# A change to a kernel

A Trainium2 kernel in raw Bass. Each change is traced through the code before it is run; then its result is given, and at the end why.

## The inputs

The reference program's inputs, by name, type and shape:

~~~text
x: float32 [32, 100, 128]
ctx_1024: float32 [32, 1444, 128]
mask_BxS_bf1: bool [32, 100]
L0_xattn_W_q: float32 [128, 128]
L0_xattn_W_k: float32 [128, 128]
L0_xattn_W_v: float32 [128, 128]
L0_xattn_W_o: float32 [128, 128]
L0_ffn_gate_w: float32 [128, 8]
L0_ffn_w1: float32 [8, 128, 512]
L0_ffn_w2: float32 [8, 512, 128]
~~~

## The kernel

This version passes the check below. Parts that the changes do not touch are left out, as marked.

~~~python
from contextlib import ExitStack
import math
import numpy as np
import concourse.bass as bass
from concourse import mybir
F32 = mybir.dt.float32
F32R = mybir.dt.float32r
U8 = mybir.dt.uint8
U32 = mybir.dt.uint32
I32 = mybir.dt.int32
ALU = mybir.AluOpType
ACT = mybir.ActivationFunctionType
AX = mybir.AxisListType
P = 128
HEADS = 16
EPS = 1e-5
CLIP = 50.0
TOP = 2
def xattn_moe(nc, x, ctx, mask, W_q, W_k, W_v, W_o, gate_w, w1, w2, out):
    B, SQ, D = x.shape
    SK = ctx.shape[1]
    E, _, F = w1.shape
    DH = D // HEADS
    TILES = -(-SK // P)
    FULL = SK // P
    TAIL = SK - FULL * P
    GROUPS = 4
    HG = HEADS // GROUPS
    GQ = HG * SQ
# ... lines 30 to 42 stand in the diff
    KEYS = [cols.stop - cols.start for cols in KEY_COLS]
    SCALE = 1.0 / math.sqrt(DH)
# ... lines 45 to 48 left out
    QB = 4
    NQ = QB * SQ
    QSTEPS = B // QB
    DVE_NORMS = 4
    FC = F // P
    CAP = B * SQ
    ROW = D + 2
    TOKEN, HOME, WEIGHT = 0, D, D + 1
    NB = 8
    YCHUNKS = 8
    YB = B // YCHUNKS
    YPOOL = YB // 4
# ... lines 61 to 90 stand in the diff
        engine.sem_inc(told, 1)
    es = ExitStack()
    with es:
        def sb(name, shape, dt=F32):
            return es.enter_context(nc.sbuf_tensor(name, shape, dt))
        def ps(name, shape):
            return es.enter_context(nc.psum_tensor(name, shape, F32))
        def sem(name):
            return es.enter_context(nc.semaphore(name))
        ident = sb("ident", [P, P])
# ... lines 101 to 105 left out
        mask_rows = sb("mask_rows", [B, SQ])
        mask_f = sb("mask_f", [SQ, B])
        w_turned = sb("w_turned", [P, 4, P])
# ... lines 109 to 112 left out
        xT = xT_and_ctx[:, 0:B * SQ]
# ... lines 114 to 116 left out
        ctxT = sb("ctxT", [P, TILES * P])
        k_full = sb("k_full", [P, KSTEPS, KC * P])
        q_full = sb("q_full", [P, SQ])
        k_hi = sb("k_hi", [P, TILES * P], F32R)
        k_lo = sb("k_lo", [P, TILES * P], F32R)
# ... lines 122 to 131 stand in the diff
        attnT = sb("attnT", [P, SQ])
# ... lines 133 to 135 left out
        rows = sb("rows", [SQ, TOP, ROW])
        zT = sb("zT", [P, SQ])
        gate_sb = sb("gate_sb", [P, E])
        logits = sb("logits", [SQ, E])
# ... lines 140 to 149 left out
        chosen = sb("chosen", [SQ, E])
        place = sb("place", [SQ, E])
# ... lines 152 to 155 left out
        base = sb("base", [SQ, E])
        before = sb("before", [SQ, SQ])
        ones = sb("ones", [SQ, SQ])
# ... lines 159 to 179 left out
        tile_in = [values[:, n * ROW:(n + 1) * ROW] for n in range(NB)]
        tile_out = [ctx_nat[1][:, n, :] for n in range(NB)]
        tile_home = [sb(f"tile_home{n}", [P, 1], U32) for n in range(NB)]
# ... lines 183 to 195 stand in the diff
        ctx_turned = sem("ctx_turned")
        ctxT_ready = sem("ctxT_ready")
        keys_projected = sem("keys_projected")
        mask_cast = sem("mask_cast")
        mask_in_psum = sem("mask_in_psum")
        mask_ready = sem("mask_ready")
        cleared = sem("cleared")
        ident_ready = sem("ident_ready")
        o_cleared = sem("o_cleared")
# ... lines 205 to 212 left out
        xT_in_psum = sem("xT_in_psum")
        xT_ready = sem("xT_ready")
        q_spread = sem("q_spread")
        q_stack_cleared = sem("q_stack_cleared")
        q_hi_ready = sem("q_hi_ready")
# ... lines 218 to 224 stand in the diff
        k_stacked = [sem(f"k_stacked{k}") for k in range(KSTEPS)]
        scores_ready = sem("scores_ready")
        exp_ready = sem("exp_ready")
        probs_ready = sem("probs_ready")
        pv_done = sem("pv_done")
# ... lines 230 to 236 left out
        gate_loaded = sem("gate_loaded")
# ... lines 238 to 247 left out
        place_ready = sem("place_ready")
# ... lines 249 to 265 left out
        tileT_ready = sem("tileT_ready")
# ... lines 267 to 280 left out
        dve_passed = sem("dve_passed")
# ... lines 282 to 287 stand in the diff
                engine.wait_ge(y_loaded[c], 16 * TOP)
                arithmetic.tensor_tensor(x_all[:, cols, :], x_all[:, cols, :], y_all[0][:, cols, :], ALU.add
                                         ).then_inc(first_added, 1)
                engine.wait_ge(first_added, c + 1)
# ... lines 292 to 295 left out
        def _(sp):
            def load_ctx(b, p):
                sp.dma_start(ctx_nat[p][:, 0:FULL, :],
                             ctx[b, 0:FULL * P, :].rearrange("(p t) d -> p t d", t=FULL)
                             ).then_inc(ctx_loaded[p], 16)
                sp.dma_start(ctx_nat[p][0:TAIL, FULL, :], ctx[b, FULL * P:SK, :]
                             ).then_inc(ctx_loaded[p], 16)
            for n, w in enumerate((W_q, W_k, W_v, W_o)):
                sp.dma_start(w_nat[:, n, :], w).then_inc(w_loaded, 16)
# ... lines 305 to 310 left out
            sp.dma_start(gate_sb[:], gate_w).then_inc(gate_loaded, 16)
# ... lines 312 to 316 left out
            def stack_keys(p, b):
                for k in range(KSTEPS):
                    sp.wait_ge(k_split, KSTEPS * b + k + 1)
# ... lines 320 to 397 left out
        def _(pool):
# ... lines 399 to 457 left out
            def route(f):
# ... lines 459 to 461 left out
                for k in range(TOP):
                    nc.gpsimd.indirect_dma_start(
                        out=expert_rows[0:E * CAP, :], out_offset=bass.IndirectOffsetOnAxis(ap=row_atu[:, k:k + 1], axis=0),
                        in_=rows[:, k, :], in_offset=None).then_inc(rows_sent, 16)
# ... lines 466 to 492 left out
        def _(pe):
            def turn_ctx(into, p, k):
                for j in range(KC):
                    n = P if k * KC + j < FULL else TAIL
                    last = nc.tensor.transpose(into[:, j * P:j * P + n], ctx_nat[p][0:n, k * KC + j, :],
                                               ident[0:n, 0:n])
                return last
# ... lines 500 to 510 stand in the diff
                                            w_turned[:, WV, :], start=True, stop=True)
                return last
            def turn_tokens(into, r):
                pe.wait_ge(normed_ready, QB * (r + 1))
                for j in range(QB):
# ... lines 516 to 565 stand in the diff
                last.then_inc(scores_ready, 1)
# ... lines 567 to 600 stand in the diff
            pe.wait_ge(q_stacked, QD)
            pe.wait_ge(k_stacked[0], KD)
            score_chunk(0, 0)
            def attend(i, p, b, last_one):
                for c in range(CHUNKS):
                    if c + 1 < CHUNKS:
# ... lines 607 to 613 stand in the diff
                        pe.wait_ge(q_stacked, QD * (b + 2))
# ... lines 615 to 628 stand in the diff
                                pe.wait_ge(o_cleared, 1)
# ... lines 630 to 636 stand in the diff
            with pe.Fori(1, B // 2 - 1) as i:
                attend(i, 0, 2 * i, False)
                attend(i, 1, 2 * i + 1, False)
            attend(B // 2 - 1, 0, B - 2, False)
# ... lines 641 to 658 stand in the diff
                pe.wait_ge(w1_ready, t + 1)
# ... lines 660 to 666 stand in the diff
            def down(t, n):
                expert = pe.value_load(table[0:1, 0, bass.ds(t, 1)], min_val=0, max_val=E - 1)
                pe.wait_ge(hidden_ready, t + 1)
# ... lines 670 to 676 stand in the diff
            turn_tile(0, 0, 0)
            def tile(t, n, i):
                if not (isinstance(t, int) and t == NT - 1):
# ... lines 680 to 690 left out
        @block.scalar
# ... lines 692 to 726 stand in the diff
            for step, (name, k) in enumerate(ALONE):
# ... lines 728 to 749 stand in the diff
            attend(1)
            with act.Fori(1, B // 2 - 1) as i:
                attend(2 * i)
                attend(2 * i + 1)
# ... lines 754 to 772 stand in the diff
                if not (isinstance(t, int) and t == NT - 1):
# ... lines 774 to 780 left out
            tile(NT - 1, 0)
# ... lines 782 to 820 stand in the diff
                    dve.wait_ge(x_loaded[r], 16)
                for b in range(r * QB, (r + 1) * QB):
                    ins = nc.vector.bn_stats(stats[:, b, :], x_all[:, b, :])
                ins.then_inc(stats_ready, 1)
# ... lines 825 to 827 left out
                ins.then_inc(moments_ready, 1)
            def first_norm(r):
                dve.wait_ge(rstd_ready, r + 1)
                for j in range(QB):
                    b = r * QB + j
                    nc.vector.tensor_scalar(normed[r][:, j, :], x_all[:, b, :], moments[:, b, 0:1],
                                            rstd[:, b:b + 1], ALU.subtract, ALU.mult).then_inc(normed_ready, 1)
            dve.wait_ge(mask_loaded, 16)
            nc.vector.tensor_copy(mask_rows[:], mask_u8[:]).then_inc(mask_cast, 1)
# ... lines 837 to 842 left out
            for r in range(2, QSTEPS):
# ... lines 844 to 854 stand in the diff
            nc.vector.tensor_copy(first_row[:], base_i[0:1, :]).then_inc(ids_step, 1)
            nc.vector.tensor_copy(home[:], home_i[:]).then_inc(homes_next, 1)
            nc.vector.tensor_copy(tile_no[:], tile_i[:]).then_inc(ids_step, 1)
# ... lines 858 to 871 stand in the diff
                for h in range(2):
                    dst = attn[:].rearrange("q (g s h d) -> q s h g d", g=GROUPS, s=2, h=2)[:, :, h, :, :]
                    r = rden[:].rearrange("q (s h) g -> q s h g", s=2)[:, :, h, :]
# ... lines 875 to 891 stand in the diff
                carry_wait(dve, dve_passed)
                nc.vector.bn_aggr(moments1[:], stats1[:]).then_inc(moments1_ready, 1)
            def norm_tokens(f):
# ... lines 895 to 897 left out
                for k in range(TOP):
# ... lines 899 to 908 stand in the diff
                carry_wait(dve, dve_passed)
                nc.vector.max_index(top_at[:], top8[:], logits[:]).then_inc(top_at_ready, 1)
                nc.vector.tensor_tensor(gate_diff[:], top8[:, 1:2], top8[:, 0:1], ALU.subtract
                                        ).then_inc(gate_diff_ready, 1)
            def pick(f):
# ... lines 914 to 916 left out
                nc.vector.tensor_tensor(picks[:], expert_ids[:].unsqueeze(1).broadcast_to([SQ, TOP, E]),
                                        top_atf[:].unsqueeze(2).broadcast_to([SQ, TOP, E]), ALU.is_equal
# ... lines 919 to 933 stand in the diff
                dve.wait_ge(weight_ready, f + 1)
                nc.vector.tensor_tensor(rows[:, 1, WEIGHT:WEIGHT + 1], rows[:, 0, WEIGHT:WEIGHT + 1], gate_exp[:],
                                        ALU.mult).then_inc(weights_ready, 1)
                dve.wait_ge(place_of_ready, f + 1)
# ... lines 938 to 952 stand in the diff
                        take_sums(b - 1)
                    if c >= 1:
# ... lines 955 to 968 stand in the diff
# ... lines 969 to 974 left out
# ... lines 975 to 981 stand in the diff
                    pick(B - 1)
            step = 0
            def chain(ins):
                nonlocal step
# ... lines 986 to 992 stand in the diff
            chain(nc.vector.tensor_copy(tiles_of[:], tiles_s[:]))
            nc.vector.tensor_scalar(unused[:], tiles_of[:], -1.0, float(CAP // P), ALU.mult, ALU.add
# ... lines 995 to 1021 left out
            def take_home(t, n, i):
                dve.wait_ge(tile_loaded[n], 16 * (i + 1))
                if not isinstance(t, int) or t >= NB:
                    dve.wait_ge(y_sent[n], 16 * i)
# ... lines 1026 to 1032 stand in the diff
                if not (isinstance(t, int) and t == NT - 1):
# ... lines 1034 to 1068 left out
~~~

## The check

Each version is built for the chip and then run in the instruction-level simulator with its race detector on. The run must end, and the outputs must be finite and agree with the reference within bounds. A version can fail by a data race, a semaphore race, a deadlock, NaN or inf, wrong values, a read of memory that it has not written, or a refusal by the build. The simulator fills memory that was never written with NaN and refuses most reads of bytes that still belong to an earlier tile. The race detector takes semaphore waits and drains, with what follows from them, as order. Queue order serves between TensorE's matmuls and transposes, except in the row-tile case below; on another engine it does not order a compute instruction's write after an earlier compute instruction's read, whatever the distance. It also counts as data races, when nothing orders them, two engines on one PSUM bank and 32-partition quadrant, reads included; two matmuls from different row tiles of one tiling mode into one bank and quadrant; and two Pool instructions in which different Q7 cores both read or both write the same 16 partitions, the cores being counted from each operand's start partition. A wait on an engine's compute instruction covers its earlier compute instructions. Most reads of SBUF or PSUM bytes last written under another tensor's name are refused, padding included.

## Change 1, to the kernel above

~~~diff
--- before.py
+++ after.py
@@ -30,13 +30,14 @@
     PAIRS = HEADS // 2
     VW = 2 * DH + 1
     PQ = 2 * SQ
-    CB = 3
-    CHUNKS = TILES * GROUPS // CB
-    RING = 8
-    LAST_CHUNK = [(t * GROUPS + GROUPS - 1) // CB for t in range(TILES)]
+    UNITS = [3, 2, 3, 2, 3, 2, 3, 2, 2, 2] * 2
+    CHUNKS = len(UNITS)
+    FIRST_UNIT = [sum(UNITS[:c]) for c in range(CHUNKS)]
+    RING = CHUNKS // 2
+    RING_UNITS = FIRST_UNIT[RING]
+    SB0, SB1 = 3, 2
     HALVES = 2 * TILES
-    LAG = 2
-    HALF_AT = [4 * (h // 6) + LAG + (2, 2, 2, 4, 4, 4)[h % 6] for h in range(HALVES)]
+    HALF_AT = [5, 5, 6, 6, 8, 8] + [10] * 6 + [12, 15, 15, 15, 18, 18, 20, 20] + [22] * 4
     KC = 4
     KSTEPS = TILES // KC
     KEY_COLS = [slice(k * KC * P, min((k + 1) * KC * P, SK)) for k in range(KSTEPS)]
@@ -61,30 +62,37 @@
     NOWHERE = 1 << 20
     NT = (TOP * B * SQ + E * (P - 1)) // P
     assert (NT - 1) % NB == 0 and CAP % P == 0
-    assert CHUNKS == 16 and TILES == 12 and B % 2 == 0 and D == P
+    assert sum(UNITS) == TILES * GROUPS and 2 * RING_UNITS == TILES * GROUPS
+    assert max(UNITS[0::2]) <= SB0 and max(UNITS[1::2]) <= SB1
+    assert TILES == 12 and B % 2 == 0 and D == P
     PREPARE = [("query", 0)]
     for k in range(KSTEPS):
         PREPARE += [("turn", k), ("key", k)]
     PREPARE += [("value", k) for k in range(KSTEPS)]
     FINISH = [("heads", 0), ("queries", 0), ("project", 0), ("tokens", 0), ("gate", 0), ("rank", 0)]
-    STEPS = (PREPARE[1:7] + FINISH[:3] + PREPARE[:1] + PREPARE[7:8] + FINISH[3:5] + PREPARE[8:] + FINISH[5:])
+    STEPS = [("turn", 0), ("turn", 1), ("key", 0), ("key", 1), ("heads", 0), ("query", 0), ("queries", 0),
+             ("turn", 2), ("project", 0), ("key", 2), ("value", 0), ("tokens", 0), ("gate", 0), ("value", 1),
+             ("value", 2), ("rank", 0)]
+    STEP_AT = [0, 1, 2, 4, 4, 5, 8, 8, 9, 10, 12, 12, 13, 14, 17, 19]
     IN_LAST = [s in FINISH for s in STEPS]
     ALONE = PREPARE[7:9] + [("first query", n) for n in range(2)] + PREPARE[9:]
     FIRST_STEPS = [s if s in PREPARE else ("norm", QSTEPS - len(FINISH) + FINISH.index(s)) for s in STEPS]
-    assert len(STEPS) == CHUNKS and QSTEPS - len(FINISH) == 2
-    PROJECTED, GATED = STEPS.index(("project", 0)), STEPS.index(("gate", 0))
-    def scratch_step(b, c):
-        if isinstance(b, int) and b == B - 1:
-            c = sum(IN_LAST[:c])
-        return len(STEPS) * b + len(ALONE) + c
+    assert len(STEPS) == len(STEP_AT) and len(STEPS) % 2 == 0 and QSTEPS - len(FINISH) == 2
+    PROJECTED, GATED = [STEP_AT[STEPS.index((name, 0))] for name in ("project", "gate")]
+    def scratch_step(b, n):
+        return len(STEPS) * b + len(ALONE) + n
+    def scratch_use(b, n):
+        use = len(ALONE) + n
+        return use % 2, len(STEPS) // 2 * b + use // 2
     def planned(b, c):
-        if isinstance(b, int) and b == 0:
-            return FIRST_STEPS[c]
-        if isinstance(b, int) and b == B - 1 and not IN_LAST[c]:
-            return None, 0
-        return STEPS[c]
-    def last_tile(c):
-        return (c * CB + CB - 1) // GROUPS
+        first = isinstance(b, int) and b == 0
+        last = isinstance(b, int) and b == B - 1
+        steps = [n for n in range(len(STEPS)) if STEP_AT[n] == c and (not last or IN_LAST[n])]
+        return [((FIRST_STEPS if first else STEPS)[n], sum(IN_LAST[:n]) if last else n) for n in steps]
+    def chunk_of(unit):
+        return max(c for c in range(CHUNKS) if FIRST_UNIT[c] <= unit)
+    def last_tile_under(c):
+        return (FIRST_UNIT[c] + UNITS[c] - 1 - RING_UNITS) // GROUPS
     def later(b, least=1):
         return not isinstance(b, int) or b >= least
     def carry_wait(engine, told):
@@ -122,10 +130,10 @@
         k_stack = [sb(f"k_stack{p}", [P, GROUPS, TILES * P], F32R) for p in range(2)]
         v_both = sb("v_both", [P, 2, TILES, PAIRS, VW])
         v_ones = [v_both[:, p, :, :, :] for p in range(2)]
-        probs = sb("probs", [P, RING, CB, GQ])
-        first_normed = probs[0:SQ, 0, :, :].rearrange("q m c -> q (m c)")[:, 0:2 * QB * D].rearrange(
+        probs = sb("probs", [P, RING_UNITS, GQ])
+        first_normed = probs[0:SQ, 0:3, :].rearrange("q m c -> q (m c)")[:, 0:2 * QB * D].rearrange(
             "q (n j d) -> q n j d", n=2, j=QB)
-        w_nat = probs[:, 1, :, :].rearrange("p m c -> p (m c)")[:, 0:4 * P].rearrange("p (n c) -> p n c", n=4)
+        w_nat = probs[:, 3:5, :].rearrange("p m c -> p (m c)")[:, 0:4 * P].rearrange("p (n c) -> p n c", n=4)
         o_raw = sb("o_raw", [P, GQ])
         rden = sb("rden", [SQ, 4, GROUPS])
         attn = sb("attn", [SQ, D])
@@ -183,13 +191,16 @@
         w1_tile = ctxT[:, 0:2 * F].rearrange("p (n f) -> p n f", n=2)
         tileT = ctxT[:, 2 * F:2 * F + 2 * P].rearrange("p (n r) -> p n r", n=2)
         hiddenT = k_full[:, 0:2, :].rearrange("p n (c r) -> p n c r", c=FC)
-        y_all = [probs[0:SQ].rearrange("p r m q -> p (r m q)")[:, 0:B * D].rearrange("q (b d) -> q b d", b=B),
+        y_all = [probs[0:SQ].rearrange("p u q -> p (u q)")[:, 0:B * D].rearrange("q (b d) -> q b d", b=B),
                  xT_and_ctx[0:SQ, 0:E * F].rearrange("q (b d) -> q b d", b=B)]
         expert_rows = nc.dram_tensor("expert_rows", [E * CAP + P, ROW], F32, kind="Internal").ap()
         outputs = nc.dram_tensor("expert_outputs", [TOP * B * SQ, D], F32, kind="Internal").ap()
-        scores = ps("scores", [P, 2, CB, 512])
+        scores = ps("scores", [P, SB0 + SB1, 512])
         o_sum = ps("o_sum", [P, 512])
-        scratch = ps("scratch", [P, 512])
+        scratch = ps("scratch", [P, 2, 512])
+        hidden_in = [scores[:, n, :] for n in range(2)]
+        y_in = [scores[:, 2 + n, 0:D] for n in range(2)]
+        turned_in = [scores[:, 4, 0:P], scratch[:, 0, 0:P]]
         x_loaded = [sem(f"x_loaded{h}") for h in range(2)]
         w_loaded = sem("w_loaded")
         mask_loaded = sem("mask_loaded")
@@ -218,7 +229,7 @@
         q_stacked = sem("q_stacked")
         ctx_loaded = [sem(f"ctx_loaded{p}") for p in range(2)]
         scratch_filled = sem("scratch_filled")
-        scratch_emptied = sem("scratch_emptied")
+        scratch_emptied = [sem(f"scratch_emptied{n}") for n in range(2)]
         k_hi_ready = sem("k_hi_ready")
         k_split = sem("k_split")
         q_split = sem("q_split")
@@ -282,6 +293,17 @@
         pool_passed = sem("pool_passed")
         sp_passed = sem("sp_passed")
         WQ, WK, WV, WO = range(4)
+        FIRST_KEYS_IN = (3, 4, 2)
+        def score_banks(c):
+            first = SB0 * (c % 2)
+            return scores[:, first:first + UNITS[c], 0:GQ]
+        def probs_of(c):
+            first = FIRST_UNIT[c] % RING_UNITS
+            return probs[:, first:first + UNITS[c], :]
+        def all_emptied(engine, b, n):
+            for late in range(2):
+                bank, use = scratch_use(b, n - 1 - late)
+                engine.wait_ge(scratch_emptied[bank], use + 1)
         def add_outputs(engine, arithmetic, start, stop, first_added, both_added):
             for c in range(YCHUNKS):
                 cols = slice(c * YB + start, c * YB + stop)
@@ -500,11 +522,11 @@
             def project_k(into, k):
                 return nc.tensor.matmul(into[:, 0:KEYS[k]], w_turned[:, WK, :], ctxT[:, KEY_COLS[k]],
                                         start=True, stop=True)
-            def project_q(b):
+            def project_q(scratch, b):
                 cols = slice(b * SQ, (b + 1) * SQ) if isinstance(b, int) else bass.ds(b * SQ, SQ)
                 last = nc.tensor.matmul(scratch[:, 0:SQ], w_turned[:, WQ, :], xT[:, cols], start=True, stop=True)
                 return last
-            def project_v(k):
+            def project_v(scratch, k):
                 for j in range(KC):
                     t = k * KC + j
                     last = nc.tensor.matmul(scratch[:, j * P:(j + 1) * P], ctxT[:, t * P:(t + 1) * P],
@@ -516,50 +538,52 @@
                     last = nc.tensor.transpose(into[:, j * SQ:(j + 1) * SQ], normed[r][:, j, :],
                                                ident[0:SQ, 0:SQ])
                 return last
-            def into_scratch(name, k, p, b, f, step):
-                if not (isinstance(step, int) and step == 0):
-                    pe.wait_ge(scratch_emptied, step)
+            def into_scratch(name, k, p, b, f, at):
+                bank, use = at
+                if not (isinstance(use, int) and use == 0):
+                    pe.wait_ge(scratch_emptied[bank], use)
+                into = scratch[:, bank, :]
                 if name == "norm":
-                    last = turn_tokens(scratch, k)
+                    last = turn_tokens(into, k)
                 elif name == "first query":
-                    last = project_q(k)
+                    last = project_q(into, k)
                 elif name == "query":
-                    last = project_q(B - 1 if isinstance(b, int) and b + 1 == B else b + 1)
+                    last = project_q(into, B - 1 if isinstance(b, int) and b + 1 == B else b + 1)
                 elif name == "turn":
-                    last = turn_ctx(scratch, p, k)
+                    last = turn_ctx(into, p, k)
                 elif name == "key":
-                    last = project_k(scratch, k)
+                    last = project_k(into, k)
                 elif name == "value":
-                    last = project_v(k)
+                    last = project_v(into, k)
                 elif name == "heads":
                     pe.wait_ge(o_taken, f + 1)
                     for n in range(4):
-                        last = nc.tensor.transpose(scratch[0:SQ, n * P:(n + 1) * P],
+                        last = nc.tensor.transpose(into[0:SQ, n * P:(n + 1) * P],
                                                    o_raw[:, n * SQ:(n + 1) * SQ], ident[:])
                 elif name == "queries":
-                    last = nc.tensor.transpose(scratch[:, 0:SQ], attn[:], ident[0:SQ, 0:SQ])
+                    last = nc.tensor.transpose(into[:, 0:SQ], attn[:], ident[0:SQ, 0:SQ])
                 elif name == "project":
-                    last = nc.tensor.matmul(scratch[0:SQ, 0:D], attnT[:], w_turned[:, WO, :],
+                    last = nc.tensor.matmul(into[0:SQ, 0:D], attnT[:], w_turned[:, WO, :],
                                             start=True, stop=True)
                 elif name == "tokens":
                     pe.wait_ge(rows_ready, f + 1)
-                    last = nc.tensor.transpose(scratch[:, 0:SQ], rows[:, 0, TOKEN:D], ident[0:SQ, 0:SQ])
+                    last = nc.tensor.transpose(into[:, 0:SQ], rows[:, 0, TOKEN:D], ident[0:SQ, 0:SQ])
                 elif name == "gate":
                     if isinstance(f, int) and f == 0:
                         pe.wait_ge(gate_loaded, 16)
-                    last = nc.tensor.matmul(scratch[0:SQ, 0:E], zT[:], gate_sb[:], start=True, stop=True)
+                    last = nc.tensor.matmul(into[0:SQ, 0:E], zT[:], gate_sb[:], start=True, stop=True)
                 else:
                     pe.wait_ge(chosen_ready, f + 1)
                     if isinstance(f, int) and f == 0:
                         pe.wait_ge(before_step, 2)
                         pe.wait_ge(rows_ones_ready, 1)
-                    nc.tensor.matmul(scratch[0:SQ, 0:E], before[:], chosen[:], start=True, stop=True)
-                    last = nc.tensor.matmul(scratch[0:SQ, E:2 * E], ones[:], chosen[:], start=True, stop=True)
+                    nc.tensor.matmul(into[0:SQ, 0:E], before[:], chosen[:], start=True, stop=True)
+                    last = nc.tensor.matmul(into[0:SQ, E:2 * E], ones[:], chosen[:], start=True, stop=True)
                 last.then_inc(scratch_filled, 1)
             def score_chunk(p, c):
-                for m in range(CB):
-                    t, g = divmod(c * CB + m, GROUPS)
-                    last = nc.tensor.matmul(scores[:, c % 2, m, 0:GQ],
+                for m in range(UNITS[c]):
+                    t, g = divmod(FIRST_UNIT[c] + m, GROUPS)
+                    last = nc.tensor.matmul(score_banks(c)[:, m, :],
                                             k_stack[p][:, g, t * P:(t + 1) * P],
                                             q_stack[p][:, :, g, :],
                                             start=True, stop=True)
@@ -567,34 +591,35 @@
             def weigh_values(p, h):
                 t, s = divmod(h, 2)
                 for g in range(GROUPS):
-                    c, m = divmod(t * GROUPS + g, CB)
+                    u = (t * GROUPS + g) % RING_UNITS
                     last = nc.tensor.matmul(o_sum[32 * g:32 * g + VW, s * PQ:(s + 1) * PQ],
                                             v_ones[p][:, t, 2 * g + s, :],
-                                            probs[:, c % RING, m, s * PQ:(s + 1) * PQ],
+                                            probs[:, u, s * PQ:(s + 1) * PQ],
                                             start=(t == 0 and s == 0), stop=(t == TILES - 1),
                                             skip_group_check=True)
                 last.then_inc(pv_done, 1)
             pe.wait_ge(w_loaded, 64)
             pe.wait_ge(ident_ready, 2)
             for n in range(4):
-                last = nc.tensor.transpose(scores[:, 1, 2, n * P:(n + 1) * P], w_nat[:, n, :], ident[:])
+                last = nc.tensor.transpose(scores[:, 3, n * P:(n + 1) * P], w_nat[:, n, :], ident[:])
             last.then_inc(w_in_psum, 1)
             pe.wait_ge(ctx_loaded[0], 32)
             pe.wait_ge(cleared, 3)
             for k in range(KSTEPS):
-                turn_ctx(scores[:, 0, k, :], 0, k).then_inc(ctx_turned, 1)
+                turn_ctx(scores[:, k, :], 0, k).then_inc(ctx_turned, 1)
             pe.wait_ge(w_turned_ready, 1)
             for k in range(KSTEPS):
                 pe.wait_ge(ctxT_ready, k + 1)
-                project_k(scores[:, 1, k, :], k).then_inc(keys_projected, 1)
+                project_k(scores[:, FIRST_KEYS_IN[k], :], k).then_inc(keys_projected, 1)
             pe.wait_ge(mask_cast, 1)
-            nc.tensor.transpose(scores[0:SQ, 0, 2, 0:B], mask_rows[:], ident[0:B, 0:B]).then_inc(mask_in_psum, 1)
+            pe.wait_ge(o_cleared, 1)
+            nc.tensor.transpose(o_sum[0:SQ, 448:448 + B], mask_rows[:], ident[0:B, 0:B]).then_inc(mask_in_psum, 1)
             for step, (name, k) in enumerate(ALONE):
                 if (name, k) == ("first query", 0):
                     for r in range(2):
-                        turn_tokens(scores[:, 0, r, :], r).then_inc(xT_in_psum, 1)
+                        turn_tokens(scores[:, r, :], r).then_inc(xT_in_psum, 1)
                     pe.wait_ge(xT_ready, 1)
-                into_scratch(name, k, 0, 0, None, step)
+                into_scratch(name, k, 0, 0, None, (step % 2, step // 2))
             pe.wait_ge(xT_ready, 2)
             pe.wait_ge(k_split, KSTEPS)
             pe.wait_ge(mask_ready, 1)
@@ -607,7 +632,7 @@
                         if later(b) or c >= 1:
                             pe.wait_ge(exp_ready, CHUNKS * b + c)
                         for k in range(1, KSTEPS):
-                            if c + 1 == k * KC * GROUPS // CB:
+                            if c + 1 == chunk_of(k * KC * GROUPS):
                                 pe.wait_ge(k_stacked[k], KD * (b + 1))
                         score_chunk(p, c + 1)
                     elif not last_one:
@@ -615,14 +640,13 @@
                         pe.wait_ge(k_stacked[0], KD * (b + 2))
                         pe.wait_ge(exp_ready, CHUNKS * b + c)
                         score_chunk(1 - p, 0)
-                    name, k = planned(b, c)
-                    if name == "turn" and k == 0:
-                        pe.wait_ge(ctx_loaded[1 - p], 32 * (i + 1 + p))
-                    if name:
-                        into_scratch(name, k, 1 - p, b + 1, b - 1, scratch_step(b, c))
+                    for (name, k), n in planned(b, c):
+                        if name == "turn" and k == 0:
+                            pe.wait_ge(ctx_loaded[1 - p], 32 * (i + 1 + p))
+                        into_scratch(name, k, 1 - p, b + 1, b - 1, scratch_use(b, n))
                     for h in range(HALVES):
                         if HALF_AT[h] == c:
-                            pe.wait_ge(probs_ready, CHUNKS * b + LAST_CHUNK[h // 2] + 1)
+                            pe.wait_ge(probs_ready, CHUNKS * b + chunk_of(h // 2 * GROUPS + GROUPS - 1) + 1)
                             if h == 0 and later(b):
                                 pe.wait_ge(o_taken, b)
                             elif h == 0:
@@ -630,7 +654,7 @@
                                 pe.wait_ge(cleared, 9)
                             weigh_values(p, h)
                         elif HALF_AT[h] == c + CHUNKS and later(b):
-                            pe.wait_ge(probs_ready, CHUNKS * (b - 1) + LAST_CHUNK[h // 2] + 1)
+                            pe.wait_ge(probs_ready, CHUNKS * (b - 1) + chunk_of(h // 2 * GROUPS + GROUPS - 1) + 1)
                             weigh_values(1 - p, h)
             attend(0, 0, 0, False)
             attend(0, 1, 1, False)
@@ -641,18 +665,18 @@
             attend(B // 2 - 1, 1, B - 1, True)
             for h in range(HALVES):
                 if HALF_AT[h] >= CHUNKS:
-                    pe.wait_ge(probs_ready, CHUNKS * (B - 1) + LAST_CHUNK[h // 2] + 1)
+                    pe.wait_ge(probs_ready, CHUNKS * (B - 1) + chunk_of(h // 2 * GROUPS + GROUPS - 1) + 1)
                     weigh_values(1, h)
             for n, (name, k) in enumerate(FINISH):
-                into_scratch(name, k, None, None, B - 1, scratch_step(B - 1, CHUNKS) + n)
-            pe.wait_ge(scratch_emptied, scratch_step(B - 1, CHUNKS) + len(FINISH))
+                into_scratch(name, k, None, None, B - 1, scratch_use(B - 1, len(FINISH) + n))
+            all_emptied(pe, B - 1, 2 * len(FINISH))
             pe.wait_ge(table_ready, 2)
             pe.wait_ge(w_experts_loaded, 16 * (1 + E))
             def turn_tile(t, n, i):
                 pe.wait_ge(tile_loaded[n], 16 * (i + 1))
                 if not isinstance(t, int) or t >= 2:
                     pe.wait_ge(tileT_ready, t - 1)
-                nc.tensor.transpose(scores[:, n % 2, 2, 0:P], tile_in[n][:, TOKEN:D], ident[:]
+                nc.tensor.transpose(turned_in[n % 2], tile_in[n][:, TOKEN:D], ident[:]
                                     ).then_inc(tile_turned, 1)
             def up(t, n):
                 pe.wait_ge(tileT_ready, t + 1)
@@ -660,7 +684,7 @@
                 if not isinstance(t, int) or t >= 2:
                     pe.wait_ge(hidden_ready, t - 1)
                 for c in range(FC):
-                    last = nc.tensor.matmul(scores[:, n % 2, 0, c * P:(c + 1) * P],
+                    last = nc.tensor.matmul(hidden_in[n % 2][:, c * P:(c + 1) * P],
                                             w1_tile[:, n % 2, c * P:(c + 1) * P], tileT[:, n % 2, :],
                                             start=True, stop=True)
                 last.then_inc(hidden_in_psum, 1)
@@ -670,7 +694,7 @@
                 if not isinstance(t, int) or t >= 2:
                     pe.wait_ge(y_ready, t - 1)
                 for c in range(FC):
-                    last = nc.tensor.matmul(scores[:, n % 2, 1, 0:D], hiddenT[:, n % 2, c, :],
+                    last = nc.tensor.matmul(y_in[n % 2], hiddenT[:, n % 2, c, :],
                                             w2_sb[:, bass.ds(expert, 1), c, :].rearrange("f o d -> f (o d)"),
                                             start=(c == 0), stop=(c == FC - 1))
                 last.then_inc(y_in_psum, 1)
@@ -692,35 +716,35 @@
         def _(act):
             act.wait_ge(w_in_psum, 1)
             nc.scalar.copy(w_turned[:, WQ:WV, :].rearrange("p n (h d g) -> p n h d g", h=HG, d=DH),
-                           scores[:, 1, 2, WQ * P:WV * P].rearrange("p (n g h d) -> p n h d g", n=2, g=GROUPS, h=HG))
-            nc.scalar.copy(w_turned[:, WV:, :].rearrange("p n d -> p (n d)"), scores[:, 1, 2, WV * P:]
+                           scores[:, 3, WQ * P:WV * P].rearrange("p (n g h d) -> p n h d g", n=2, g=GROUPS, h=HG))
+            nc.scalar.copy(w_turned[:, WV:, :].rearrange("p n d -> p (n d)"), scores[:, 3, WV * P:]
                            ).then_inc(w_turned_ready, 1)
             for k in range(KSTEPS):
                 act.wait_ge(ctx_turned, k + 1)
-                nc.scalar.copy(ctxT[:, KEY_COLS[k]], scores[:, 0, k, 0:KEYS[k]]).then_inc(ctxT_ready, 1)
-            def take(name, k, b, f, step):
+                nc.scalar.copy(ctxT[:, KEY_COLS[k]], scores[:, k, 0:KEYS[k]]).then_inc(ctxT_ready, 1)
+            def take(name, k, b, f, step, bank):
                 if name not in ("norm", "turn", "key", "first query", "query", "queries", "tokens"):
                     return
                 act.wait_ge(scratch_filled, step + 1)
                 if name == "norm":
-                    nc.scalar.copy(xT[:, k * NQ:(k + 1) * NQ], scratch[:, 0:NQ]).then_inc(scratch_emptied, 1)
+                    nc.scalar.copy(xT[:, k * NQ:(k + 1) * NQ], scratch[:, bank, 0:NQ]).then_inc(scratch_emptied[bank], 1)
                 elif name == "turn":
-                    nc.scalar.copy(ctxT[:, KEY_COLS[k]], scratch[:, 0:KEYS[k]]).then_inc(scratch_emptied, 1)
+                    nc.scalar.copy(ctxT[:, KEY_COLS[k]], scratch[:, bank, 0:KEYS[k]]).then_inc(scratch_emptied[bank], 1)
                 elif name == "key":
                     if later(b):
                         act.wait_ge(k_split, KSTEPS * (b - 1) + k + 1)
-                    nc.scalar.copy(k_full[:, k, 0:KEYS[k]], scratch[:, 0:KEYS[k]]).then_inc(scratch_emptied, 1)
+                    nc.scalar.copy(k_full[:, k, 0:KEYS[k]], scratch[:, bank, 0:KEYS[k]]).then_inc(scratch_emptied[bank], 1)
                 elif name == "first query":
                     if k:
                         act.wait_ge(q_split, k)
-                    nc.scalar.copy(q_full[:], scratch[:, 0:SQ]).then_inc(scratch_emptied, 1)
+                    nc.scalar.copy(q_full[:], scratch[:, bank, 0:SQ]).then_inc(scratch_emptied[bank], 1)
                 elif name == "query":
                     act.wait_ge(q_split, b + 1)
-                    nc.scalar.copy(q_full[:], scratch[:, 0:SQ]).then_inc(scratch_emptied, 1)
+                    nc.scalar.copy(q_full[:], scratch[:, bank, 0:SQ]).then_inc(scratch_emptied[bank], 1)
                 elif name == "queries":
-                    nc.scalar.copy(attnT[:], scratch[:, 0:SQ]).then_inc(scratch_emptied, 1)
+                    nc.scalar.copy(attnT[:], scratch[:, bank, 0:SQ]).then_inc(scratch_emptied[bank], 1)
                 else:
-                    nc.scalar.copy(zT[:], scratch[:, 0:SQ]).then_inc(scratch_emptied, 1)
+                    nc.scalar.copy(zT[:], scratch[:, bank, 0:SQ]).then_inc(scratch_emptied[bank], 1)
             def second_share(f):
                 act.wait_ge(gate_diff_ready, f + 1)
                 nc.scalar.activation(gate_exp[:], gate_diff[:], ACT.Exp).then_inc(gate_exp_ready, 1)
@@ -728,22 +752,21 @@
                 if (name, k) == ("first query", 0):
                     for r in range(2):
                         act.wait_ge(xT_in_psum, r + 1)
-                        nc.scalar.copy(xT[:, r * NQ:(r + 1) * NQ], scores[:, 0, r, 0:NQ]).then_inc(xT_ready, 1)
+                        nc.scalar.copy(xT[:, r * NQ:(r + 1) * NQ], scores[:, r, 0:NQ]).then_inc(xT_ready, 1)
                 if name == "value":
                     act.wait_ge(scratch_filled, step + 1)
                     nc.scalar.copy(v_ones[0][:, k * KC:(k + 1) * KC, :, 0:2 * DH],
-                                   scratch[:].rearrange("p (t n d) -> p t n d", t=KC, n=PAIRS)
-                                   ).then_inc(scratch_emptied, 1)
-                take(name, k, 0, None, step)
+                                   scratch[:, step % 2, :].rearrange("p (t n d) -> p t n d", t=KC, n=PAIRS)
+                                   ).then_inc(scratch_emptied[step % 2], 1)
+                take(name, k, 0, None, step, step % 2)
             def attend(b):
                 for c in range(CHUNKS):
                     act.wait_ge(scores_ready, CHUNKS * b + c + 1)
                     if later(b) or c >= RING:
-                        act.wait_ge(pv_done, HALVES * b + 2 * last_tile(c - RING) + 2)
-                    nc.scalar.activation(probs[:, c % RING, :, :], scores[:, c % 2, :, 0:GQ], ACT.Exp,
-                                         scale=SCALE).then_inc(exp_ready, 1)
-                    name, k = planned(b, c)
-                    take(name, k, b + 1, b - 1, scratch_step(b, c))
+                        act.wait_ge(pv_done, HALVES * b + 2 * last_tile_under(c) + 2)
+                    nc.scalar.activation(probs_of(c), score_banks(c), ACT.Exp, scale=SCALE).then_inc(exp_ready, 1)
+                    for (name, k), n in planned(b, c):
+                        take(name, k, b + 1, b - 1, scratch_step(b, n), scratch_use(b, n)[0])
                     if c == GATED + 2 and later(b):
                         second_share(b - 1)
             attend(0)
@@ -754,19 +777,19 @@
             attend(B - 2)
             attend(B - 1)
             for n, (name, k) in enumerate(FINISH):
-                take(name, k, None, B - 1, scratch_step(B - 1, CHUNKS) + n)
+                take(name, k, None, B - 1, scratch_step(B - 1, len(FINISH) + n), scratch_use(B - 1, len(FINISH) + n)[0])
             second_share(B - 1)
             nc.scalar.activation(warm[:], gate_diff[:], ACT.Gelu_apprx_tanh)
             def take_tile(t, n):
                 act.wait_ge(tile_turned, t + 1)
                 if not isinstance(t, int) or t >= 2:
                     act.wait_ge(hidden_in_psum, t - 1)
-                nc.scalar.copy(tileT[:, n % 2, :], scores[:, n % 2, 2, 0:P]).then_inc(tileT_ready, 1)
+                nc.scalar.copy(tileT[:, n % 2, :], turned_in[n % 2]).then_inc(tileT_ready, 1)
             def gelu(t, n):
                 act.wait_ge(hidden_in_psum, t + 1)
                 if not isinstance(t, int) or t >= 2:
                     act.wait_ge(y_in_psum, t - 1)
-                nc.scalar.activation(hiddenT[:, n % 2, :, :], scores[:, n % 2, 0, :].rearrange("p (c r) -> p c r", c=FC),
+                nc.scalar.activation(hiddenT[:, n % 2, :, :], hidden_in[n % 2].rearrange("p (c r) -> p c r", c=FC),
                                      ACT.Gelu_apprx_tanh).then_inc(hidden_ready, 1)
             take_tile(0, 0)
             def tile(t, n):
@@ -782,39 +805,41 @@
         @block.vector
         def _(dve):
             nc.vector.memset(o_sum[:], 0.0).then_inc(o_cleared, 1)
-            def split_keys(b, k, step):
+            def split_keys(b, k, at):
                 cols = KEY_COLS[k]
-                dve.wait_ge(scratch_emptied, step + 1)
+                bank, use = at
+                dve.wait_ge(scratch_emptied[bank], use + 1)
                 if later(b):
                     dve.wait_ge(k_stacked[k], KD * b)
                 nc.vector.tensor_copy(k_hi[:, cols], k_full[:, k, 0:KEYS[k]]).then_inc(k_hi_ready, 1)
                 dve.wait_ge(k_hi_ready, KSTEPS * b + k + 1)
                 nc.vector.tensor_tensor(k_lo[:, cols], k_full[:, k, 0:KEYS[k]], k_hi[:, cols].bitcast(F32),
                                         ALU.subtract).then_inc(k_split, 1)
-            def split_queries(b, step):
-                dve.wait_ge(scratch_emptied, step + 1)
+            def split_queries(b, at):
+                bank, use = at
+                dve.wait_ge(scratch_emptied[bank], use + 1)
                 if later(b):
                     dve.wait_ge(q_spread, QS * b)
                 nc.vector.tensor_copy(q_parts[:, 0, :], q_full[:]).then_inc(q_hi_ready, 1)
                 dve.wait_ge(q_hi_ready, b + 1)
                 nc.vector.tensor_tensor(q_parts[:, 1, :], q_full[:], q_parts[:, 0, :].bitcast(F32), ALU.subtract
                                         ).then_inc(q_split, 1)
-            def split(name, k, b, step):
+            def split(name, k, b, at):
                 if name == "key":
-                    split_keys(b, k, step)
+                    split_keys(b, k, at)
                 if name == "query":
-                    split_queries(b + 1, step)
-            def take_values(p, k, step):
+                    split_queries(b + 1, at)
+            def take_values(p, k, step, bank):
                 dve.wait_ge(scratch_filled, step + 1)
                 nc.vector.tensor_copy(v_ones[p][:, k * KC:(k + 1) * KC, :, 0:2 * DH],
-                                      scratch[:].rearrange("p (t n d) -> p t n d", t=KC, n=PAIRS)
-                                      ).then_inc(scratch_emptied, 1)
+                                      scratch[:, bank, :].rearrange("p (t n d) -> p t n d", t=KC, n=PAIRS)
+                                      ).then_inc(scratch_emptied[bank], 1)
             def first_keys(k):
                 cols = KEY_COLS[k]
                 dve.wait_ge(keys_projected, k + 1)
-                nc.vector.tensor_copy(k_hi[:, cols], scores[:, 1, k, 0:KEYS[k]]).then_inc(k_hi_ready, 1)
+                nc.vector.tensor_copy(k_hi[:, cols], scores[:, FIRST_KEYS_IN[k], 0:KEYS[k]]).then_inc(k_hi_ready, 1)
                 dve.wait_ge(k_hi_ready, k + 1)
-                nc.vector.tensor_tensor(k_lo[:, cols], scores[:, 1, k, 0:KEYS[k]], k_hi[:, cols].bitcast(F32),
+                nc.vector.tensor_tensor(k_lo[:, cols], scores[:, FIRST_KEYS_IN[k], 0:KEYS[k]], k_hi[:, cols].bitcast(F32),
                                         ALU.subtract).then_inc(k_split, 1)
             def moments_of(r):
                 if r < 2:
@@ -844,11 +869,11 @@
                 moments_of(r)
                 if r == 3:
                     for n in range(2):
-                        split_queries(n, ALONE.index(("first query", n)))
+                        split_queries(n, divmod(ALONE.index(("first query", n)), 2)[::-1])
             for r in range(2, DVE_NORMS):
                 first_norm(r)
             dve.wait_ge(mask_in_psum, 1)
-            nc.vector.tensor_copy(mask_f[:], scores[0:SQ, 0, 2, 0:B]).then_inc(mask_ready, 1)
+            nc.vector.tensor_copy(mask_f[:], o_sum[0:SQ, 448:448 + B]).then_inc(mask_ready, 1)
             dve.wait_ge(ids_step, 4)
             nc.vector.tensor_copy(expert_ids[:], expert_ids_i[:]).then_inc(ids_step, 1)
             nc.vector.tensor_copy(base[:], base_i[:]).then_inc(ids_step, 1)
@@ -858,14 +883,15 @@
             dve.wait_ge(ids_step, 8)
             def clip(b, c):
                 dve.wait_ge(exp_ready, CHUNKS * b + c + 1)
-                chunk = probs[:, c % RING, :, :].rearrange("p m q -> p (m q)")
+                chunk = probs_of(c).rearrange("p u q -> p (u q)")
                 nc.vector.tensor_scalar(chunk, chunk, LOW, HIGH, ALU.max, ALU.min).then_inc(probs_ready, 1)
             def take_sums(b):
                 dve.wait_ge(pv_done, HALVES * (b + 1))
                 nc.vector.tensor_copy(o_raw[:], o_sum[:, 0:GQ]).then_inc(o_taken, 1)
-            def heads(f, step):
+            def heads(f, step, at):
+                bank, use = at
                 dve.wait_ge(scratch_filled, step + 1)
-                sums = scratch[0:SQ, :].rearrange("q (s h g w) -> q s h g w", s=2, h=2, g=GROUPS)
+                sums = scratch[0:SQ, bank, :].rearrange("q (s h g w) -> q s h g w", s=2, h=2, g=GROUPS)
                 nc.vector.reciprocal(rden[:].rearrange("q (s h) g -> q s h g", s=2),
                                      sums[:, :, :, :, 2 * DH]).then_inc(rden_ready, 1)
                 dve.wait_ge(rden_ready, f + 1)
@@ -875,17 +901,18 @@
                     ins = nc.vector.tensor_tensor(
                         dst, sums[:, :, h, :, h * DH:(h + 1) * DH],
                         r.unsqueeze(3).broadcast_to([SQ, 2, GROUPS, DH]), ALU.mult)
-                ins.then_inc(scratch_emptied, 1)
+                ins.then_inc(scratch_emptied[bank], 1)
             def tokens_of(f):
                 return x_all[:, bass.ds(f, 1), :].rearrange("q o d -> q (o d)")
-            def project(f, step):
+            def project(f, step, at):
+                bank, use = at
                 dve.wait_ge(scratch_filled, step + 1)
                 if isinstance(f, int) and f == 0:
                     dve.wait_ge(mask_ready, 1)
-                nc.vector.scalar_tensor_tensor(out=tokens_of(f), in0=scratch[0:SQ, 0:D],
+                nc.vector.scalar_tensor_tensor(out=tokens_of(f), in0=scratch[0:SQ, bank, 0:D],
                                                scalar=mask_f[:, bass.ds(f, 1)], in1=tokens_of(f),
-                                               op0=ALU.mult, op1=ALU.add).then_inc(scratch_emptied, 1)
-                dve.wait_ge(scratch_emptied, step + 1)
+                                               op0=ALU.mult, op1=ALU.add).then_inc(scratch_emptied[bank], 1)
+                dve.wait_ge(scratch_emptied[bank], use + 1)
                 carry_wait(dve, dve_passed)
                 nc.vector.bn_stats(stats1[:], tokens_of(f)).then_inc(stats1_ready, 1)
                 dve.wait_ge(stats1_ready, f + 1)
@@ -899,10 +926,11 @@
                     ins = nc.vector.tensor_scalar(rows[:, k, TOKEN:D], tokens_of(f), moments1[:, 0:1],
                                                   rstd1[:, 1:2], ALU.subtract, ALU.mult)
                 ins.then_inc(rows_ready, 1)
-            def best_two(f, step):
+            def best_two(f, step, at):
+                bank, use = at
                 dve.wait_ge(scratch_filled, step + 1)
-                nc.vector.tensor_copy(logits[:], scratch[0:SQ, 0:E]).then_inc(scratch_emptied, 1)
-                dve.wait_ge(scratch_emptied, step + 1)
+                nc.vector.tensor_copy(logits[:], scratch[0:SQ, bank, 0:E]).then_inc(scratch_emptied[bank], 1)
+                dve.wait_ge(scratch_emptied[bank], use + 1)
                 carry_wait(dve, dve_passed)
                 nc.vector.max(top8[:], logits[:]).then_inc(top_ready, 1)
                 dve.wait_ge(top_ready, f + 1)
@@ -919,15 +947,16 @@
                                         ).then_inc(picks_ready, 1)
                 dve.wait_ge(picks_ready, f + 1)
                 nc.vector.tensor_tensor(chosen[:], picks[:, 0, :], picks[:, 1, :], ALU.add).then_inc(chosen_ready, 1)
-            def rank(f, step):
+            def rank(f, step, at):
+                bank, use = at
                 dve.wait_ge(gate_exp_ready, f + 1)
                 nc.vector.tensor_scalar(gate_sum[:], gate_exp[:], 1.0, None, ALU.add).then_inc(gate_sum_ready, 1)
                 dve.wait_ge(scratch_filled, step + 1)
-                nc.vector.tensor_tensor(place[:], scratch[0:SQ, 0:E], base[:], ALU.add).then_inc(place_ready, 1)
+                nc.vector.tensor_tensor(place[:], scratch[0:SQ, bank, 0:E], base[:], ALU.add).then_inc(place_ready, 1)
                 dve.wait_ge(gate_sum_ready, f + 1)
                 nc.vector.reciprocal(rows[:, 0, WEIGHT:WEIGHT + 1], gate_sum[:]).then_inc(weight_ready, 1)
-                nc.vector.tensor_tensor(base[:], scratch[0:SQ, E:2 * E], base[:], ALU.add
-                                        ).then_inc(scratch_emptied, 1)
+                nc.vector.tensor_tensor(base[:], scratch[0:SQ, bank, E:2 * E], base[:], ALU.add
+                                        ).then_inc(scratch_emptied[bank], 1)
                 dve.wait_ge(place_ready, f + 1)
                 nc.vector.tensor_tensor(place_of[:], picks[:], place[:].unsqueeze(1).broadcast_to([SQ, TOP, E]),
                                         ALU.mult).then_inc(place_of_ready, 1)
@@ -938,15 +967,15 @@
                 nc.vector.tensor_reduce(row_at[:], place_of[:], AX.X, ALU.add).then_inc(row_at_ready, 1)
                 dve.wait_ge(row_at_ready, f + 1)
                 nc.vector.tensor_copy(row_atu[:], row_at[:]).then_inc(routes_ready, 1)
-            def finish(name, f, step):
+            def finish(name, f, step, at):
                 if name == "heads":
-                    heads(f, step)
+                    heads(f, step, at)
                 if name == "project":
-                    project(f, step)
+                    project(f, step, at)
                 if name == "gate":
-                    best_two(f, step)
+                    best_two(f, step, at)
                 if name == "rank":
-                    rank(f, step)
+                    rank(f, step, at)
             def attend(p, b):
                 for c in range(CHUNKS):
                     if c == HALF_AT[-1] + 1 - CHUNKS and later(b):
@@ -955,14 +984,13 @@
                         clip(b, c - 1)
                     elif later(b):
                         clip(b - 1, CHUNKS - 1)
-                    name, k = planned(b, c)
                     if later(b) and c == PROJECTED + 2:
                         norm_tokens(b - 1)
-                    if name == "value":
-                        take_values(1 - p, k, scratch_step(b, c))
-                    if c:
-                        split(*planned(b, c - 1), b + 1, scratch_step(b, c - 1))
-                    finish(name, b - 1, scratch_step(b, c))
+                    for (name, k), n in planned(b, c):
+                        if name == "value":
+                            take_values(1 - p, k, scratch_step(b, n), scratch_use(b, n)[0])
+                        split(name, k, b + 1, scratch_use(b, n))
+                        finish(name, b - 1, scratch_step(b, n), scratch_use(b, n))
                     if later(b) and c == GATED + 1:
                         pick(b - 1)
             attend(0, 0)
@@ -975,7 +1003,7 @@
             clip(B - 1, CHUNKS - 1)
             take_sums(B - 1)
             for n, (name, k) in enumerate(FINISH):
-                finish(name, B - 1, scratch_step(B - 1, CHUNKS) + n)
+                finish(name, B - 1, scratch_step(B - 1, len(FINISH) + n), scratch_use(B - 1, len(FINISH) + n))
                 if name == "project":
                     norm_tokens(B - 1)
                 if name == "gate":
@@ -986,7 +1014,7 @@
                 step += 1
                 ins.then_inc(table_step, 1)
                 dve.wait_ge(table_step, step)
-            dve.wait_ge(scratch_emptied, scratch_step(B - 1, CHUNKS) + len(FINISH))
+            all_emptied(dve, B - 1, 2 * len(FINISH))
             chain(nc.vector.scalar_tensor_tensor(out=tiles_i[:], in0=base[0:1, :], scalar=float(P - 1),
                                                  in1=first_row[:], op0=ALU.add, op1=ALU.subtract))
             chain(nc.vector.tensor_scalar(tiles_s[:], tiles_i[:], int(math.log2(P)), None, ALU.arith_shift_right))
@@ -1026,7 +1054,7 @@
                 nc.vector.tensor_copy(tile_home[n][:], tile_in[n][:, HOME:HOME + 1]).then_inc(home_ready, 1)
             def weigh(t, n):
                 dve.wait_ge(y_in_psum, t + 1)
-                nc.vector.tensor_scalar(tile_out[n], scores[:, n % 2, 1, 0:D], tile_in[n][:, WEIGHT:WEIGHT + 1],
+                nc.vector.tensor_scalar(tile_out[n], y_in[n % 2], tile_in[n][:, WEIGHT:WEIGHT + 1],
                                         None, ALU.mult).then_inc(y_ready, 1)
             place_w1(0, 0)
             def tile(t, n, i):
~~~

### Trace

1. The hunks in diff order.
 - Constants: UNITS/CHUNKS (20), RING_UNITS, HALF_AT, STEPS/STEP_AT; `scratch_use` gives (bank, use).
 - `probs` becomes `[P, RING_UNITS, GQ]`; `first_normed`, `w_nat` and `y_all` are re-viewed.
 - PSUM: `scores` 5 banks, `o_sum` 1, `scratch` 2. `scratch_emptied` becomes two semaphores.
 - Helpers `score_banks`, `probs_of`, `all_emptied`.
 - PE: scratch bank per step, first-phase banks, mask into `o_sum` 448.., new chunk loop, expert tiles in new banks.
 - ACT and DVE: the same moves; `split` now runs in the chunk of its step.

2. Sizes. One half of UNITS sums to 3+2+3+2+3+2+3+2+2+2 = 24, twice 48 = TILES*GROUPS. FIRST_UNIT is 0,3,5,8,10,13,15,18,20,22,24,27,29,32,34,37,39,42,44,46. Even chunks hold at most 3 units and odd ones 2, so the asserts hold. PSUM is 5+1+2 = 8 banks, the 8 the Trainium skill gives per partition. `probs` keeps 24 units. `chunk 19` uses ring units 22 and 23, so no chunk wraps.

3. First-phase banks. Weights go to bank 3, ctx to 0,1,2, keys to 3,4,2. Does key 0 overwrite bank 3 before ACT copies the weights? `pe.wait_ge(w_turned_ready, 1)` closes it. Key 2 into bank 2 follows `ctxT_ready >= 3`. Score chunk 0 (banks 0-2) and chunk 1 (banks 3,4) follow `k_split >= KSTEPS` and `xT_ready >= 2`, so DVE and ACT have left all five.

4. Mask in `o_sum`. PE waits `o_cleared` before the transpose, DVE copies it after `mask_in_psum`, and PE waits `mask_ready` before attending. Later `start=(t == 0 and s == 0)` clears each quadrant's bits, so bits left by the transpose do no harm. B is 32 (QSTEPS = 8), so columns 448..479 fit.

5. Ring. Chunk 10 writes units 0..2 and waits `24*b + 2`: halves 0,1, at c=5. Chunk 14 gives (36-24)//4 = 3, eight halves, met at c=10. Chunk 0 of the next batch gives (2-24)//4 = -6, 24b-10, so 14 halves of the previous batch; units 24..26 are tile 6, halves 12 and 13. Chunk 8 gives -1, all 24 halves, met at c=2. Each is met before PE could need that exp, so no cycle arises here.

6. Halves. Tile 5 ends at unit 23 in chunk 9; halves 10,11 at c=10 wait clip 9, which DVE does at c=10 ahead of that chunk's steps. Tile 11 ends in chunk 19, weighed at c=2 of the next batch; `take_sums` comes at 22+1-20 = 3. `heads` at c=4 waits `o_taken`. Closed.

7. Scratch counts. ALONE has 5 steps; `first query` 0 is step 2, bank 0, use 1, and `split_queries` gets (0,1), waiting for 2. In the main loop bank is (5+n)%2 and use is 8b+(5+n)//2; 16 steps per batch keep the parity. Each refill waits for the preceding emptying of its bank, so ACT and DVE increments on one semaphore stay ordered. `all_emptied` covers n = 11 and 10.

8. The old single bank made every step wait for the step just before it. What now orders a step after the copy that produces its SBUF operand? A step waits only for step n-2:
 - key 0 (n=2) waits turn 0 (n=0); key 1 (3) waits turn 1 (1).
 - queries (6) waits heads (4); project (8) waits queries (6); key 2 (9) waits turn 2 (7).
 - tokens is n=11 and gate n=12. Gate uses bank (5+12)%2 = 1, whose earlier user is n=10, value 0.
 So `pe.wait_ge(scratch_emptied[bank], use)` for gate is met by DVE's `take_values`, not by the `zT` copy, which increments bank 0.

9. Does another wait cover `zT`? The gate branch waits only `gate_loaded` on the first f, then reads `zT[:]`. PE at c=13 waits `exp_ready >= 20b+13`, the exp of chunk 12. ACT at c=12 issues that activation first and then `take` of tokens, `nc.scalar.copy(zT[:], scratch[:, bank, 0:SQ])`. The exp therefore does not cover the later copy. Half 12 at c=12 waits for clip 11 on DVE, no help. No half falls at 13, and `k_stacked` is waited on at c=5 and 12 only. From b=1 onwards the gate matmul's read of `zT` and the ACT write are unordered.

10. The last batch keeps only FINISH steps, numbered 0..5 contiguously. Heads is n=0, bank 1; queries n=1, bank 0, whose earlier user is rank of the previous batch. Queries at c=8 reads `attn`, written by DVE at its c=4. PE by then has waited for clip 2, done at DVE c=3. That is unordered as well.

11. The tail is starker: heads n=6 bank 1, queries n=7 bank 0, project n=8 bank 1. `queries` follows `heads` directly on PE and waits only for n=5, rank, so it transposes `attn` while DVE still has to normalise. `project` waits for heads' emptying, not for the ACT copy into `attnT`. `rows_ready` and `chosen_ready` do save tokens and rank.

12. Remaining places. The expert phase puts `hidden_in` in banks 0,1, `y_in` in 2,3, `turned_in` in 4 and scratch 0; `all_emptied` precedes it and the two-deep waits remain. Whether the left-out `q_spread` lines suit query coming before key 2 cannot be settled.

13. Weighing. The ring, the banks and the counts hold up. The alternation of scratch banks drops the producer-to-consumer wait for tokens to gate in every batch from b=1, and for heads to queries and queries to project at the end. These are missing orders on any schedule, so the race detector should report one, first on `zT`. Stale values or a read of unwritten `zT` depend on timing and rank below it.

Verdict before the run: it fails with a data race (chance of passing: 4 in 100).

### Result

The version failed with a data race.

~~~text
RaceCondition: Single-core race (core 0)
READ(zT) without proper synchronization with prior op WRITE(zT) which is Activation instruction #67, but this READ is only synchronized with Activation instructions through #66.
Prior Instruction I-3858 : ACT TensorCopy wait:S[scratch_filled]>=33 out=[dt.float32@zT_set:[[100, 128], [1, 100]]] in=[dt.float32@scratch_set:[[1024, 128], [1, 100]]]  update:S[scratch_emptied0]++1
Current Instruction I-1547 :  PE Matmult wait:S[gate_loaded]>=16 out=[dt.float32@scratch_set+512:[[1024, 100], [1, 8]]] in=[dt.float32@gate_sb_set:[[8, 128], [1, 8]], dt.float32@zT_set:[[100, 128], [1, 100]]] start_tensor_calc=True stop_tensor_calc=True tile_size=(128, 128) tile_position=(0, 0)  update:S[scratch_filled]++1
~~~

## Trying a fix

Steps 8 and 9 found it. `scratch_filled` >= 33 is 5+16+11+1, batch 1's tokens copy into `zT`; it updates `scratch_emptied0`, while gate waited on bank 1. Steps 10 and 11 give the same slip for queries and project. Each needs the preceding step's emptying.

~~~diff
--- before.py
+++ after.py
@@ -543,4 +543,6 @@
                 if not (isinstance(use, int) and use == 0):
                     pe.wait_ge(scratch_emptied[bank], use)
+                if name in ("queries", "project", "gate"):
+                    pe.wait_ge(scratch_emptied[1 - bank], use + bank)
                 into = scratch[:, bank, :]
                 if name == "norm":
~~~

The preceding step has use `use` on bank 0 when this one is on bank 1, else `use - 1` on bank 1, so its emptying makes the count `use + bank`. Gate, queries and project then follow their operand's copy in every batch and in the tail. In the loop the awaited copies sit in earlier chunks than the waiting step, so a cycle is unlikely. The left-out stacking and spreading lines, written for the old step order, are the main remaining risk. Chance of passing: 77 in 100.

The patched version passed the check.

The run confirms that the race on `zT` is gone and that the count `use + bank` brings no deadlock; it was not run on a chip. "Each needs the preceding step's emptying" holds for gate, the last batch and the tail. In the batches before the last, queries and project already had their producers covered. There the added wait of queries, for the query copy, orders nothing new, because PE has by then waited for the exp of chunk 7, which ACT issues after that copy. The added wait of project, for turn 2, is more order than needed. The missing orders on `attn` and `attnT` were never reported or tested alone.

## Why change 1 failed

The rule is the checker's, shown in the message: a wait on an engine's compute instruction covers its earlier compute instructions, not later ones. With one bank the replaced line, `pe.wait_ge(scratch_emptied, step)`, waited for the step just before, which was the `zT` copy, and so protected this read.

The fault holds on a chip too: the Trainium skill's overview says engines run in parallel, ordered only by semaphores, so the matmul could read old or partly written `zT`.

The trace in hindsight. The verdict before the run was right, and steps 8 and 9 decided it with the pair that the message names. Step 9 has a false aside, "`k_stacked` is waited on at c=5 and 12 only": `pe.wait_ge(k_stacked[0], KD * (b + 2))` also runs at c=19. That is after gate and orders nothing here.

Step 10 named a further missing order, heads to queries in the last batch, and step 11 named heads to queries and queries to project in the tail. Step 10 left out queries to project in the last batch: project at c=9 waits for heads' emptying and the exp of chunk 8, which ACT issues before the copy into `attnT`. The patched version orders all of these; no run shows them reported. Step 12 left the `q_spread` lines open; the patched version keeps that step order and meets no fault in the simulator.

To carry over. When a single scratch buffer that serialised a chain of steps is split into alternating banks, list each step that reads an SBUF result of an earlier step, and find a wait that covers that result's producer, either on the producer or on something ordered after it. The wait for the bank's previous user serves only where that user is the producer or is ordered after it.
